# A change to a kernel

A Trainium2 kernel in raw Bass. Each change is traced through the code before it is run; then its result is given, and at the end why.

## The inputs

From the reference program:

~~~python
kernel_name = 'mk_seq_postln_d1_jaxref_r8_70a0e4'
~~~

The reference program's inputs, by name, type and shape:

~~~text
L0_attn_states: float32 [8, 256, 128]
L0_attn_Wq: float32 [128, 1024]
L0_attn_bq: float32 [1024]
L0_attn_Wk: float32 [128, 1024]
L0_attn_bk: float32 [1024]
L0_attn_Wv: float32 [128, 1024]
L0_attn_bv: float32 [1024]
L0_attn_Wo: float32 [1024, 128]
L0_attn_bo: float32 [128]
L0_ffn_centroids: float32 [8, 128]
L0_ffn_ln_g: float32 [8, 128]
L0_ffn_ln_b: float32 [8, 128]
L0_ffn_w1: float32 [8, 512, 128]
L0_ffn_b1: float32 [8, 512]
L0_ffn_w2: float32 [8, 128, 512]
L0_ffn_b2: float32 [8, 128]
~~~

## The kernel

This version passes the check below. Parts that the changes do not touch are left out, as marked.

~~~python
import math
from contextlib import ExitStack
import concourse.bass as bass
from concourse import mybir
from concourse.alu_op_type import AluOpType as ALU
ACT = mybir.ActivationFunctionType
AX = mybir.AxisListType
F32 = mybir.dt.float32
F32R = mybir.dt.float32r
BF16 = mybir.dt.bfloat16
F16 = mybir.dt.float16
I32 = mybir.dt.int32
U32 = mybir.dt.uint32
P = 128
EPS = 1e-5
BLOCK_TILES = 4
# ... lines 17 to 23 stand in the diff
VALUE_FACTOR = 4096.0
def value_units(k):
    if k < 0:
        return (0, 1)
    if k < 5:
        return ((2, 3), (4,), (5,), (6,), (7, 8))[k]
    return (k + 4,)
def bank_plan(groups):
    last = groups // 8 - 1
# ... lines 33 to 41 left out
def slot_plan(blocks):
    plan = {3: [("csum", 0, None)]}
    for b in range(blocks):
        for h in range(2):
            if b >= 1:
                plan.setdefault(8 * (b - 1) + 1 + h, []).append(("xT", b, h))
            plan.setdefault(8 * (b + 1) + 3 + h, []).append(("attn", b, h))
        plan.setdefault(8 * (b + 1) + 5, []).append(("aff", b, None))
# ... lines 50 to 56 stand in the diff
    E, F, _ = w1.shape
    N = B * S
    DH = 64
    C = HD // P
    BLOCKS = N // BLOCK
    FK = F // P
# ... lines 63 to 65 left out
    SLOTS = E * N + PAD_TILES * P
# ... lines 67 to 70 left out
    with ExitStack() as ctx:
        def sb(name, shape, dt=F32):
            return ctx.enter_context(nc.sbuf_tensor(name, shape, dt))
        def sem(name):
            return ctx.enter_context(nc.semaphore(name))
        ps_scores = ctx.enter_context(nc.psum_tensor("ps_scores", [P, 3, 512], F32))
        ps_ctx = ctx.enter_context(nc.psum_tensor("ps_ctx", [P, 2, 512], F32))
        ps_work = ctx.enter_context(nc.psum_tensor("ps_work", [P, WORK_BANKS, 512], F32))
        ps_proj = ctx.enter_context(nc.psum_tensor("ps_proj", [P, 512], F32))
        EX = BLOCK_TILES * DV
        beside = ps_ctx[:, :, EX:EX + P]
        beside_aff = ps_ctx[:, 0, EX + P:EX + P + BLOCK_TILES * E]
        beside_rank = ps_ctx[:, 1, EX + P:EX + P + BLOCK_TILES * E]
        ps_down = [ps_scores[:, 2, 0:D], ps_proj[:, 0:D]]
        ident = sb("ident", [P, P])
        before = sb("before", [P, P], BF16)
# ... lines 87 to 93 stand in the diff
        fill = sb("fill", [P, ROW])
        small_rows = sb("small_rows", [P, P])
        small = sb("small", [P, P])
        bv_parts = sb("bv_parts", [P, HD], F32R)
        b2_all = sb("b2_all", [P, E, D])
        x_all = sb("x_all", [P, N // P, D])
# ... lines 100 to 115 left out
        aT = sb("aT", [P, BLOCK])
        bv_row = sb("bv_row", [1, HD])
        y = sb("y", [P, BLOCK_TILES, D])
        stats = sb("stats", [P, BLOCK_TILES, 6])
        mv = sb("mv", [P, BLOCK_TILES, 2])
        squares = sb("squares", [P, 2, BLOCK_TILES, 1])
        roots = sb("roots", [P, 2, BLOCK_TILES, 1])
        rvar = sb("rvar", [P, BLOCK_TILES, 1])
# ... lines 124 to 139 stand in the diff
        seen = sb("seen", [P, E], BF16)
        block_sum = sb("block_sum", [P, E, 1])
        slot8 = sb("slot8", [P, BLOCK_TILES, E])
        slot8c = sb("slot8c", [P, BLOCK_TILES, E])
        slot_f = sb("slot_f", [P, BLOCK_TILES, 1])
        slot_i = sb("slot_i", [P, BLOCK_TILES], U32)
# ... lines 146 to 164 left out
        def over_weights(side, parts, width):
            at = taken[side]
            taken[side] += parts * width
            return free[side][:, at:taken[side]].rearrange("p (a d) -> p a d", a=parts)
        wst = over_weights(0, RING, WBC)
# ... lines 170 to 176 stand in the diff
        fz = over_weights(1, 2, D)
        sd3 = sb("sd3", [P, 2, 1])
# ... lines 179 to 191 left out
        bv_loaded = sem("bv_loaded")
        bv_cleared = sem("bv_cleared")
# ... lines 194 to 199 stand in the diff
        wk_split = sem("wk_split")
        wv_split = sem("wv_split")
# ... lines 202 to 204 left out
        dve_step = sem("dve_step")
# ... lines 206 to 216 left out
        beside_drained = sem("beside_drained")
        xT_split = sem("xT_split")
        yT_ready = sem("yT_ready")
        xsum_ready = sem("xsum_ready")
        aff_taken = sem("aff_taken")
        pay_ready = sem("pay_ready")
        cT_hi_ready = sem("cT_hi_ready")
        proj_filled = sem("proj_filled")
        proj_drained = sem("proj_drained")
# ... lines 226 to 229 left out
        top_ready = sem("top_ready")
        expneg_ready = sem("expneg_ready")
        chosen_ready = sem("chosen_ready")
        seen_ready = sem("seen_ready")
        slot_ready = sem("slot_ready")
        scatter_begun = sem("scatter_begun")
        scattered = sem("scattered")
# ... lines 237 to 239 left out
        slots_loaded = [sem(f"slots_loaded{n}") for n in range(LOADS)]
        wst_loaded = [sem(f"wst_loaded{n}") for n in range(RING)]
# ... lines 242 to 248 stand in the diff
        h_filled = sem("h_filled")
        hT_ready = sem("hT_ready")
# ... lines 251 to 253 left out
        stored = [sem(f"stored{n}") for n in range(LOADS)]
        GROUPS = 8 * BLOCKS
# ... lines 256 to 259 left out
        def work(kind, n):
            at = place_in_plan[(kind, n)]
# ... lines 262 to 265 left out
        def table_row(n, engine, most, tiles=TILES):
# ... lines 267 to 270 left out
        BQ, BK, BO, B1, LG, LB, CEN = 0, C, 2 * C, 2 * C + 1, 2 * C + 1 + E * FK, 2 * C + 1 + E * FK + E, 2 * C + 1 + E * FK + 2 * E
        SMALL = CEN + E
        N_SMALL = 5
        HALF = HD // 2
        block = ctx.enter_context(nc.Block())
        @block.sync
        def _(sp):
# ... lines 278 to 283 stand in the diff
                    if h == 0 and n == 1:
                        sp.dma_start(bv_row[:], bv.rearrange("(o n) -> o n", o=1)).then_inc(bv_loaded, 16)
            sp.dma_start(stage[:, 3 * HD:4 * HD].rearrange("p (c d) -> p c d", c=C),
                         Wo.rearrange("(c p) d -> p c d", p=P)).then_inc(wout_loaded, 16)
            sp.dma_start(x_all[:, BLOCK_TILES:, :], x_tiles[:, BLOCK_TILES:, :]).then_inc(x_loaded[1], 16)
            sp.wait_ge(exp_done, 2)
            sp.dma_start(w1n[:].rearrange("p (e k) d -> p e k d", e=E),
                         w1.rearrange("e (k p) d -> p e k d", p=P)).then_inc(wffn_loaded, 16)
            sp.dma_start(w2n[:], w2.rearrange("e d f -> d e f")).then_inc(wffn_loaded, 16)
            sp.dma_start(b2_all[:].rearrange("p e d -> p (e d)"),
                         b2.rearrange("e d -> (e d)").partition_broadcast(P)).then_inc(wffn_loaded, 16)
            sp.wait_ge(consts_ready, 1)
            tiles = SLOTS // P
            per = tiles // 4
            view = slots.rearrange("(n p) c -> p n c", p=P)
            for n in range(4):
                sp.dma_start(view[:, n * per:(n + 1) * per, :],
                             fill[:].unsqueeze(1).broadcast_to([P, per, ROW])).then_inc(slots_filled, 16)
            sp.wait_ge(table_ready, 1)
# ... lines 303 to 321 left out
        def _(pool):
            count = [0]
            def link(ins):
                count[0] += 1
                ins.then_inc(pool_step, 1)
                pool.wait_ge(pool_step, count[0])
            pool.memset(small_rows[:], 0.0).then_inc(memset_done, 1)
            link(pool.memset(ident[:], 0.0))
            pool.affine_select(out=ident[:], in_=ident[:], compare_op=ALU.not_equal, fill=1.0, base=0,
                               pattern=[[-1, P]], channel_multiplier=1).then_inc(ident_ready, 1)
            pool.memset(bv_parts[:].bitcast(F32), 0.0).then_inc(bv_cleared, 1)
            link(pool.memset(fill[:], 0.0))
            link(pool.iota(fill[:].bitcast(I32)[:, TOKEN:TOKEN + 1], pattern=[[0, 1]], base=N, channel_multiplier=1))
            pool.nop().then_inc(consts_ready, 1)
            link(pool.memset(ones[:], 1.0))
# ... lines 337 to 343 stand in the diff
            link(pool.memset(upto[:], 1.0))
            link(pool.affine_select(out=upto[:], in_=upto[:], compare_op=ALU.is_ge, fill=0.0, base=0,
                                    pattern=[[1, E], [-1, E]], channel_multiplier=0))
            link(pool.memset(v_hi[:, :, :, DH:DV], VALUE_FACTOR))
            link(pool.memset(log_factor[:], math.log(PROB_FACTOR)))
            link(pool.memset(pay[:], 0.0))
# ... lines 350 to 354 left out
            def mask(g, par):
                for part, (start, end, step) in enumerate(((0, 2 * BLOCK, S), (2 * BLOCK, 3 * BLOCK, P))):
                    pool.wait_ge(exp_done, 2 * g + part + 1)
                    v = probs[:, par, start:end].rearrange("p (n q) -> p n q", q=step)[:, :, 0:P]
                    pool.affine_select(out=v, in_=v, compare_op=ALU.is_ge, fill=0.0, base=0,
                                       pattern=[[0, 4], [1, P]], channel_multiplier=-1).then_inc(probs_masked, 1)
            def root(b):
                pool.wait_ge(var_ready, b + 1)
                pool.tensor_tensor(roots[:], squares[:], minus_half[:], ALU.pow).then_inc(rstd_ready, 1)
            def sum_xT(b):
                wait(pool, aff_taken, b)
                pool.wait_ge(xT_split, 2 * (b + 1))
                pool.tensor_tensor(yT[:], xT_hi[:, b % 2, :].bitcast(F32), xT_lo[:, b % 2, :].bitcast(F32),
                                   ALU.add).then_inc(xsum_ready, 1)
            def add_attn(b):
                pool.wait_ge(xsum_ready, b + 1)
                pool.wait_ge(proj_drained, b + 1)
                pool.tensor_tensor(yT[:], yT[:], aT[:], ALU.add).then_inc(yT_ready, 1)
            def scatter(b, t):
# ... lines 374 to 380 stand in the diff
            for k in range(GROUPS):
                i, s = k % 8, k // 8
# ... lines 383 to 385 left out
                if s >= 1 and i == 3:
                    add_attn(s - 1)
                if s >= 1 and i == 4:
                    root(s - 1)
                if s >= 2 and i < BLOCK_TILES:
# ... lines 391 to 397 stand in the diff
            for j in range(TILES):
                pool.wait_ge(fin_ready, j + 1)
                pool.indirect_dma_start(out_rows, bass.IndirectOffsetOnAxis(
                    ap=xg.bitcast(U32)[:, j % LOADS, TOKEN:TOKEN + 1], axis=0), fin[:, j % RING, :], None,
                    bounds_check=N - 1, oob_is_err=False).then_inc(stored[j % LOADS], 16)
            for q in range(LOADS):
                pool.wait_ge(stored[q], 16 * len(range(q, TILES, LOADS)))
        @block.scalar
        def _(act):
            def tanh_qk(g):
                for kind, dst, base in (("q", qT, BQ), ("k", kT, BK)):
                    b, n = work(kind, g)
                    act.wait_ge(work_filled[b], n)
                    act.activation(dst[:, g % 2, :], ps_work[:, b, :], ACT.Tanh,
                                   bias=small[:, base + g % 8:base + g % 8 + 1]).then_inc(work_drained[b], 1)
            def tanh_v(m):
# ... lines 414 to 416 left out
                act.activation(v32[:, m % 2, :], ps_work[:, b, :], ACT.Tanh).then_inc(work_drained[b], 1)
# ... lines 418 to 427 left out
            def high_ctx(g):
                b, n = work("ctxT", g)
                act.wait_ge(work_filled[b], n)
                act.copy(cT_hi[:, g % 2, :], ps_work[:, b, :]).then_inc(cT_hi_ready, 1)
            def tanh_out(b):
                act.wait_ge(proj_filled, b + 1)
                act.activation(aT[:], ps_proj[:], ACT.Tanh, bias=small[:, BO:BO + 1]).then_inc(proj_drained, 1)
            def exp_gate(blk):
                act.wait_ge(top_ready, blk + 1)
                act.activation(exp_neg[:], gate[:], ACT.Exp, scale=-1.0).then_inc(expneg_ready, 1)
            def high_weights(n, h):
                at = n * HD + h * HALF
                act.wait_ge(wqkv_loaded[n][h], 16)
                act.copy(w_hi[n][:, h * HALF:(h + 1) * HALF], stage[:, at:at + HALF]).then_inc(w_hi_ready[n][h], 1)
# ... lines 442 to 450 stand in the diff
            act.copy(small[:, 0:2 * C], ps_ctx[:, 0, 0:2 * C]).then_inc(small_ready, 1)
            high_weights(2, 0)
            act.wait_ge(small_ready, 1)
            tanh_qk(0)
            act.wait_ge(consts_ready, 2)
            for m in value_units(-1):
                tanh_v(m)
            high_weights(2, 1)
            act.wait_ge(small_turned, 2)
            act.copy(small[:, 2 * C:SMALL], ps_ctx[:, 1, 2 * C:SMALL]).then_inc(small_ready, 1)
            act.wait_ge(small_ready, 2)
            for k in range(GROUPS):
# ... lines 463 to 471 left out
                if k == GROUPS - 1:
                    high_probs(k)
                if k >= 2:
# ... lines 475 to 481 stand in the diff
                        tanh_v(m)
                if k == 0:
# ... lines 484 to 490 stand in the diff
                dst = wbv[:, n, 0:F] if n < E else w2T[:, (n - E) * F:(n - E + 1) * F]
# ... lines 492 to 502 stand in the diff
            act.wait_ge(scattered, 16 * BLOCKS * BLOCK_TILES)
            for j in range(RING):
                act.dma_start(xg[:, j, :], slots[bass.ds(first_rows[j], P), :]).then_inc(slots_loaded[j], 16)
            def relu(j):
                act.wait_ge(h_filled, j + 1)
                for k in range(FK):
                    act.activation(hT[:, j % 2, k * P:(k + 1) * P], ps_scores[:, j % 2, k * P:(k + 1) * P], ACT.Relu,
# ... lines 510 to 516 stand in the diff
            for j in range(TILES + 3):
                if j < TILES:
# ... lines 519 to 523 left out
        def _(dve):
            links = [0]
            def link(ins):
                links[0] += 1
                ins.then_inc(dve_step, 1)
                dve.wait_ge(dve_step, links[0])
            def low_weights(n, h):
                at = n * HD + h * HALF
                dve.wait_ge(w_hi_ready[n][h], 1)
                dve.tensor_tensor(w_lo[n][:, h * HALF:(h + 1) * HALF], stage[:, at:at + HALF],
                                  w_hi[n][:, h * HALF:(h + 1) * HALF],
                                  ALU.subtract).then_inc((wq_split, wk_split, wv_split)[n], 1)
            def split_bv(h):
                cols = slice(h * HALF, (h + 1) * HALF)
                link(dve.tensor_copy(bv_parts[0:1, cols], bv_row[:, cols]))
                dve.tensor_tensor(bv_parts[32:33, cols], bv_row[:, cols], bv_parts[0:1, cols],
                                  ALU.subtract).then_inc(bv_split, 1)
            def split_xT(blk, src, cols):
# ... lines 542 to 548 stand in the diff
                wait(dve, xsum_ready, blk - 1)
                hi, lo = (w[:, blk % 2, h * 2 * P:(h + 1) * 2 * P].rearrange("p (a c) -> p a c", a=2)
                          for w in (xT_hi, xT_lo))
                link(dve.tensor_copy(hi, src))
                dve.tensor_tensor(lo, src, hi, ALU.subtract).then_inc(beside_drained, 1)
                dve.sem_inc(xT_split, 1)
            def normalise(g):
# ... lines 556 to 558 left out
                dve.tensor_tensor(ctxn[:, g % 2].rearrange("p t h d -> p h t d"), c[:, :, :, 0:DH],
                                  rden[:].broadcast_to([P, 2, BLOCK_TILES, DH]), ALU.mult).then_inc(ctx_normed, 1)
            def low_probs(g, part):
                cols = (slice(0, 2 * BLOCK), slice(2 * BLOCK, 3 * BLOCK))[part]
                dve.wait_ge(p_hi_ready, 2 * g + part + 1)
                dve.tensor_tensor(p_lo[:, g % 2, cols], probs[:, g % 2, cols], p_hi[:, g % 2, cols],
                                  ALU.subtract).then_inc(probs_ready, 1)
            def split_v(m):
# ... lines 567 to 569 left out
                src, hi = v32[:, m % 2, :].rearrange("p (h d) -> p h d", d=DH), v_hi[:, t, heads, 0:DH]
                link(dve.tensor_scalar(hi, src, VALUE_FACTOR, None, ALU.mult))
                dve.scalar_tensor_tensor(out=v_lo[:, t, heads, :], in0=src, scalar=VALUE_FACTOR, in1=hi,
                                         op0=ALU.mult, op1=ALU.subtract).then_inc(v_split, 1)
            def low_ctx(g):
                b, n = work("ctxT", g)
                dve.wait_ge(cT_hi_ready, g + 1)
                dve.tensor_tensor(cT_lo[:, g % 2, :], ps_work[:, b, :], cT_hi[:, g % 2, :],
                                  ALU.subtract).then_inc(work_drained[b], 1)
            def stats_of(tiles):
                for t in tiles:
                    last = dve.bn_stats(stats[:, t, :], y[:, t, :])
                return last
            def moments():
                for t in range(BLOCK_TILES):
                    last = dve.bn_aggr(mv[:, t, :], stats[:, t, :])
                link(last)
                var = mv[:, :, 1:2]
                link(dve.tensor_scalar(squares[:, 0], var, EPS, None, ALU.add))
                dve.reciprocal(rvar[:], squares[:, 0])
# ... lines 590 to 597 stand in the diff
                dve.sem_inc(beside_drained, 1)
# ... lines 599 to 647 stand in the diff
            def take_ranks_beside(blk):
                add_region(beside_rank)
                dve.sem_inc(beside_drained, 1)
            def take_ranks(blk):
                b, n = work("rank", blk)
                dve.wait_ge(work_filled[b], n)
                add_region(ps_work[:, b, 0:BLOCK_TILES * E])
                dve.sem_inc(work_drained[b], 1)
            def place(blk):
# ... lines 657 to 659 left out
                dve.tensor_copy(pay[:].bitcast(I32)[:, :, TOKEN:TOKEN + 1], token_f[:]).then_inc(pay_ready, 1)
                dve.tensor_scalar(token_f[:], token_f[:], float(BLOCK), None, ALU.add)
            def place_slots(blk):
                link(dve.tensor_tensor(slot8c[:], slot8[:], chosen[:], ALU.mult))
                link(dve.tensor_reduce(slot_f[:], slot8c[:], AX.X, ALU.add))
                dve.tensor_copy(slot_i[:].unsqueeze(2), slot_f[:]).then_inc(slot_ready, 1)
# ... lines 666 to 672 stand in the diff
            dve.wait_ge(bv_cleared, 1)
# ... lines 674 to 682 stand in the diff
            dve.memset(seen[:], 0.0).then_inc(seen_ready, 1)
            def drain_beside(k):
                for kind, b, h in slots_of.get(k, ()):
                    if kind == "xT":
                        split_xT_beside(b, h)
# ... lines 688 to 694 stand in the diff
                        take_ranks_beside(b)
            dve.wait_ge(x_loaded[1], 16)
            for k in range(GROUPS):
# ... lines 698 to 713 left out
                if k == 1:
                    dve.wait_ge(wout_hi_ready, 1)
                    dve.tensor_tensor(w_lo[3][:], stage[:, 3 * HD:4 * HD], w_hi[3][:], ALU.subtract).then_inc(wout_split, 1)
# ... lines 717 to 721 left out
                if s >= 1 and i == (6 if s == BLOCKS - 1 else 7):
                    place(s - 1)
                    place_slots(s - 1)
            low_ctx(GROUPS - 2)
            normalise(GROUPS - 1)
            low_ctx(GROUPS - 1)
            wbv = wb[:].rearrange("p (e c) -> p e c", e=E)
# ... lines 729 to 742 stand in the diff
            link(dve.tensor_tensor(over[:], n_e[:].unsqueeze(2).broadcast_to([P, E, 16]),
                                   thresholds[:].unsqueeze(1).broadcast_to([P, E, 16]), ALU.is_gt))
            link(dve.tensor_reduce(tiles_e[:].unsqueeze(2), over[:], AX.X, ALU.add))
            dve.tensor_scalar(jump[:], tiles_e[:], -float(P), float(N), ALU.mult, ALU.add)
            link(dve.tensor_tensor(ends8[:], upto[:], tiles_e[:].unsqueeze(1).broadcast_to([P, E, E]), ALU.mult))
            link(dve.tensor_reduce(ends[:].unsqueeze(2), ends8[:], AX.X, ALU.add))
            link(dve.tensor_tensor(past[:], tile_ids[:].unsqueeze(2).broadcast_to([P, TILES, E]),
                                   ends[:].unsqueeze(1).broadcast_to([P, TILES, E]), ALU.is_ge))
            dve.tensor_scalar(row_of[:], tile_ids[:], float(P), None, ALU.mult)
            link(dve.tensor_tensor(past_t[:], past[:], jump[:].unsqueeze(1).broadcast_to([P, TILES, E]), ALU.mult))
            dve.tensor_reduce(exp_of[:].unsqueeze(2), past[:], AX.X, ALU.add)
            link(dve.tensor_reduce(skipped[:].unsqueeze(2), past_t[:], AX.X, ALU.add))
# ... lines 755 to 765 stand in the diff
                dve.wait_ge(wst_loaded[j % RING], 16 * (j // RING + 1))
                dve.tensor_scalar(hin[:, p, :], ps_work[:, p, 0:P], w[:, F + FK:F + FK + 1],
                                  w[:, F + FK + 1:F + FK + 2], ALU.mult, ALU.add).then_inc(hin_ready, 1)
            dve.wait_ge(table_ready, 1)
            experts = table_row(0, mybir.EngineType.DVE, E - 1)
            def add_b2(j):
                e = experts[j]
                dve.wait_ge(f_filled, j + 1)
                dve.tensor_tensor(fy[:, j % 2, :], ps_down[j % 2],
                                  b2_all[:].rearrange("p e d -> p (e d)")[:, bass.ds(e * D, D)],
                                  ALU.add).then_inc(f_drained, 1)
            def residual(j):
                dve.wait_ge(f_drained, j + 1)
                dve.wait_ge(twice_ready, j + 1)
                dve.scalar_tensor_tensor(out=fz[:, j % 2, :], in0=fy[:, j % 2, :],
                                         scalar=xg[:, j % LOADS, ALPHA:ALPHA + 1], in1=xx[:, j % RING, :],
                                         op0=ALU.mult, op1=ALU.add).then_inc(fz_ready, 1)
# ... lines 783 to 788 left out
            def inverse_out(j):
                dve.wait_ge(sdout_ready, j + 1)
                dve.reciprocal(rs3[:, j % 2, :], sd3[:, j % 2, :]).then_inc(rs3_ready, 1)
            def norm_out(j):
                p = j % 2
                dve.wait_ge(rs3_ready, j + 1)
                if j >= RING:
                    dve.wait_ge(stored[(j - RING) % LOADS], 16 * ((j - RING) // LOADS + 1))
# ... lines 797 to 803 stand in the diff
        @block.tensor
        def _(pe):
# ... lines 806 to 812 left out
            def transposes(b, tiles):
                for t in range(BLOCK_TILES):
                    last = pe.transpose(ps_work[:, b, t * P:(t + 1) * P], tiles[t], ident[:])
                last.then_inc(work_filled[b], 1)
            def product3(o, lhs, rhs, start=True, stop=True):
                pe.matmul(o, lhs[0], rhs[0], start=start, stop=False)
                pe.matmul(o, lhs[0], rhs[1], start=False, stop=False)
                return pe.matmul(o, lhs[1], rhs[0], start=False, stop=stop)
# ... lines 821 to 827 stand in the diff
                    pe.wait_ge(xT_split, 2 * (blk + 1))
                for w, kind in enumerate(("q", "k")):
# ... lines 830 to 835 left out
            def project_v(m):
                blk, t, half = m // 8, m % 4, m % 8 // 4
                if m in (0, 4):
                    pe.wait_ge(wv_split, 1 + half)
                    pe.wait_ge(bv_split, 1 + half)
                if m == 0:
                    pe.wait_ge(consts_ready, 2)
                if m % 8 == 0:
                    pe.wait_ge(xT_split, 2 * (blk + 1))
                b = fill_work("v", m)
                toks, cols = slice(t * P, (t + 1) * P), slice(half * 512, (half + 1) * 512)
                pe.matmul(ps_work[:, b, :], ones_rows[:], bv_parts[:, cols], start=True, stop=False)
                product3(ps_work[:, b, :], (xT_hi[:, blk % 2, toks], xT_lo[:, blk % 2, toks]),
                         (w_hi[2][:, cols], w_lo[2][:, cols]), start=False).then_inc(work_filled[b], 1)
            def scores(g):
                drained("k", g)
                par = g % 2
                def second_tile(hh, bb):
                    rows, o, at = slice(hh * DH, (hh + 1) * DH), bb * S + P, hh * S + bb * P
# ... lines 855 to 869 left out
            def contexts(g):
                pair, par = g % 8, g % 2
                if pair % 4 == 0:
                    pe.wait_ge(v_split, g // 4 * 4 + 4)
                pe.wait_ge(probs_ready, 2 * (g + 1))
                wait(pe, beside_drained, slots_before[g + 1])
                wait(pe, ctx_normed, g)
                for bb in range(2):
                    for hh in range(2):
                        h = 2 * pair + hh
                        first, second = hh * BLOCK + bb * S, 2 * BLOCK + hh * S + bb * P
                        for qt, kt, at in ((0, 0, first), (1, 0, first + P), (1, 1, second)):
                            cols, tok = slice(at, at + P), 2 * bb + kt
                            o = ps_ctx[:, hh, (2 * bb + qt) * DV:(2 * bb + qt + 1) * DV]
                            pe.matmul(o, p_hi[:, par, cols], v_hi[:, tok, h, :], start=(kt == 0), stop=False)
                            pe.matmul(o[:, 0:DH], p_hi[:, par, cols], v_lo[:, tok, h, :], start=False, stop=False)
                            last = pe.matmul(o, p_lo[:, par, cols], v_hi[:, tok, h, :], start=False,
                                             stop=(kt == qt))
                for kind, b, h in slots_of.get(g + 1, ()):
                    last = write_beside(kind, b, h)
                last.then_inc(ctx_ready, 1)
# ... lines 891 to 894 left out
            def project_out(g):
                blk, c = g // 8, g % 8
                if g == 0:
                    pe.wait_ge(wout_split, 1)
                if c == 0:
                    wait(pe, proj_drained, blk)
                drained("ctxT", g)
                cols = slice(c * P, (c + 1) * P)
                last = product3(ps_proj[:], (w_hi[3][:, cols], w_lo[3][:, cols]),
                                (cT_hi[:, g % 2, :], cT_lo[:, g % 2, :]), start=(c == 0), stop=(c == C - 1))
                if c == C - 1:
                    last.then_inc(proj_filled, 1)
            def two_beside(tiles):
                for n, tile in enumerate(tiles):
                    last = pe.transpose(beside[:, n, :], tile, ident[:])
# ... lines 910 to 926 left out
            def affinities(o):
                for t in range(BLOCK_TILES):
                    last = pe.matmul(o[:, t * E:(t + 1) * E], yT[:, t * P:(t + 1) * P], cenT[:], start=True, stop=True)
                return last
            def ranks(o):
                pe.matmul(o, before[:], chosen[:].rearrange("p t e -> p (t e)"), start=True, stop=False)
                pe.matmul(o, ones[:], seen[:].unsqueeze(1).broadcast_to([P, BLOCK_TILES, E]), start=False, stop=False)
                for t in range(BLOCK_TILES - 1):
                    later = BLOCK_TILES - 1 - t
                    last = pe.matmul(o[:, (t + 1) * E:], ones[:], chosen[:, t:t + 1, :].broadcast_to([P, later, E]),
                                     start=False, stop=(later == 1))
                return last
            def turn_attn(blk):
                pe.wait_ge(proj_drained, blk + 1)
                b = fill_work("attn", blk)
                transposes(b, [aT[:, t * P:(t + 1) * P] for t in range(BLOCK_TILES)])
            def last_affinities(blk):
                pe.wait_ge(yT_ready, blk + 1)
                b = fill_work("aff", blk)
                affinities(ps_work[:, b, 0:BLOCK_TILES * E]).then_inc(work_filled[b], 1)
            def last_ranks(blk):
                pe.wait_ge(chosen_ready, blk + 1)
                pe.wait_ge(seen_ready, blk + 1)
                b = fill_work("rank", blk)
                ranks(ps_work[:, b, 0:BLOCK_TILES * E]).then_inc(work_filled[b], 1)
            pe.wait_ge(ident_ready, 1)
            for n in range(WARM_MATMULS):
                pe.matmul(ps_scores[:, 0, 0:P], ident[:], ident[:], start=True, stop=True)
# ... lines 955 to 965 stand in the diff
                if k + 1 < GROUPS:
                    project_qk(k + 1)
                if k >= 1:
                    if k == 1:
                        pe.wait_ge(small_ready, 2)
                    contexts(k - 1)
# ... lines 972 to 978 left out
            def turn_weights(n):
                pe.wait_ge(exp_done, 2 * GROUPS)
                if n >= 3:
                    pe.wait_ge(turn_drained, n - 2)
                for k in range(FK):
                    src = w1n[:, n * FK + k, :] if n < E else w2n[:, n - E, k * P:(k + 1) * P]
# ... lines 985 to 1004 stand in the diff
            pe.matmul(ps_work[:, b, 0:E], ones[:], seen[:], start=True, stop=False)
# ... lines 1006 to 1018 stand in the diff
                    pe.wait_ge(hT_ready, FK * (j - 1))
                for k in range(FK):
                    last = pe.matmul(ps_scores[:, j % 2, k * P:(k + 1) * P], wst[:, j % RING, k * P:(k + 1) * P],
                                     hin[:, j % 2, :], start=True, stop=True)
                last.then_inc(h_filled, 1)
            def down(j):
                e = experts[j]
                pe.wait_ge(hT_ready, FK * (j + 1))
                if j >= 2:
                    pe.wait_ge(f_drained, j - 1)
                for k in range(FK):
                    last = pe.matmul(ps_down[j % 2], hT[:, j % 2, k * P:(k + 1) * P],
                                     w2T[:, bass.ds(e * F + k * P, D)], start=(k == 0), stop=(k == FK - 1))
                last.then_inc(f_filled, 1)
# ... lines 1033 to 1064 left out
~~~

## The check

Each version is built for the chip and then run in the instruction-level simulator with its race detector on. The run must end, and the outputs must be finite and agree with the reference within bounds. A version can fail by a data race, a semaphore race, a deadlock, NaN or inf, wrong values, a read of memory that it has not written, or a refusal by the build. The simulator fills memory that was never written with NaN and refuses most reads of bytes that still belong to an earlier tile. The race detector takes semaphore waits and drains, with what follows from them, as order. Queue order serves between TensorE's matmuls and transposes, except in the row-tile case below; on another engine it does not order a compute instruction's write after an earlier compute instruction's read, whatever the distance. It also counts as data races, when nothing orders them, two engines on one PSUM bank and 32-partition quadrant, reads included; two matmuls from different row tiles of one tiling mode into one bank and quadrant; and two Pool instructions in which different Q7 cores both read or both write the same 16 partitions, the cores being counted from each operand's start partition. A wait on an engine's compute instruction covers its earlier compute instructions. Most reads of SBUF or PSUM bytes last written under another tensor's name are refused, padding included.

## Change 1, to the kernel above

~~~diff
--- before.py
+++ after.py
@@ -17,7 +17,7 @@
 BLOCK = BLOCK_TILES * P
 PAD_TILES = 8
 ROW = P + 4
-ALPHA, TOKEN, RSTD = P, P + 1, P + 2
+ALPHA, TOKEN, BACK = P, P + 1, P + 2
 LOADS = 12
 RING = 4
 PROB_FACTOR = 16.0
@@ -50,7 +50,8 @@
         plan.setdefault(8 * (b + 1) + (6 if b == blocks - 2 else 7), []).append(("rank", b, None))
     return {k: v for k, v in plan.items() if k < 8 * blocks}
 WORK_BANKS = 2
-WARM_MATMULS = 14
+WARM_MATMULS = 8
+KEEP_WARM = 6
 def attention_moe(nc, x, Wq, bq, Wk, bk, Wv, bv, Wo, bo, cen, ln_g, ln_b, w1, b1, w2, b2, out):
     B, S, D = x.shape
     HD = Wq.shape[1]
@@ -87,7 +88,7 @@
         ones = sb("ones", [P, P], BF16)
         ones_rows = sb("ones_rows", [P, P], F32R)
         region = sb("region", [P, E])
-        expert_ids = sb("expert_ids", [P, E])
+        ids_below = sb("ids_below", [P, E])
         thresholds = sb("thresholds", [P, 16])
         upto = sb("upto", [P, E, E])
         tile_ids = sb("tile_ids", [P, TILES])
@@ -124,16 +125,16 @@
         inner = sb("inner", [P, BLOCK_TILES, 1])
         minus_half = sb("minus_half", [P, 2, BLOCK_TILES, 1])
         ones32 = sb("ones32", [P, P])
-        csum = sb("csum", [P, E])
-        mean_part = sb("mean_part", [P, BLOCK_TILES, E])
         gate = sb("gate", [P, BLOCK_TILES, 1])
+        both = sb("both", [P, BLOCK_TILES, 1])
         pay = sb("pay", [P, BLOCK_TILES, ROW])
         yT = sb("yT", [P, BLOCK])
         cenT = sb("cenT", [P, E])
         aff = sb("aff", [P, BLOCK_TILES, E])
-        top = sb("top", [P, BLOCK_TILES, 8])
-        top_at = sb("top_at", [P, BLOCK_TILES, 8], U32)
-        top_f = sb("top_f", [P, BLOCK_TILES, 1])
+        top = sb("top", [P, BLOCK_TILES, 1])
+        best = sb("best", [P, BLOCK_TILES, E])
+        best_id = sb("best_id", [P, BLOCK_TILES, E])
+        first = sb("first", [P, BLOCK_TILES, 1])
         exp_neg = sb("exp_neg", [P, BLOCK_TILES, 1])
         exp_one = sb("exp_one", [P, BLOCK_TILES, 1])
         chosen = sb("chosen", [P, BLOCK_TILES, E], BF16)
@@ -170,7 +171,6 @@
         xx = over_weights(0, RING, D)
         fin = over_weights(0, RING, D)
         xg = over_weights(1, LOADS, ROW)
-        nrm = over_weights(1, 2, D)
         hin = over_weights(1, 2, P)
         hT = over_weights(1, 2, FK * P)
         fy = over_weights(1, 2, D)
@@ -194,6 +194,7 @@
         small_loaded = sem("small_loaded")
         wffn_loaded = sem("wffn_loaded")
         small_turned = sem("small_turned")
+        first_x_turned = sem("first_x_turned")
         small_ready = sem("small_ready")
         slots_filled = sem("slots_filled")
         wq_split = sem("wq_split")
@@ -242,7 +243,6 @@
         fz_ready = sem("fz_ready")
         st3_ready = sem("st3_ready")
         rs3_ready = sem("rs3_ready")
-        nrm_ready = sem("nrm_ready")
         twice_ready = sem("twice_ready")
         nT_filled = sem("nT_filled")
         hin_ready = sem("hin_ready")
@@ -278,6 +278,11 @@
             x_tiles = x_rows.rearrange("(t p) d -> p t d", p=P)
             sp.dma_start(x_all[:, 0:BLOCK_TILES, :], x_tiles[:, 0:BLOCK_TILES, :]).then_inc(x_loaded[0], 16)
             for h in range(2):
+                if h == 1:
+                    sp.wait_ge(memset_done, 1)
+                    for row, n, src in ((BO, 1, bo.rearrange("(c p) -> c p", p=P)), (B1, E * FK, b1.rearrange("e (k p) -> (e k) p", p=P)),
+                                        (LG, E, ln_g), (LB, E, ln_b), (CEN, E, cen)):
+                        sp.dma_start(small_rows[row:row + n, :], src).then_inc(small_loaded, 16)
                 for n, w in enumerate((Wq, Wk, Wv)):
                     at = n * HD + h * HALF
                     sp.dma_start(stage[:, at:at + HALF], w[:, h * HALF:(h + 1) * HALF]).then_inc(wqkv_loaded[n][h], 16)
@@ -337,7 +342,7 @@
             link(pool.affine_select(out=before[:], in_=ones[:], compare_op=ALU.is_gt, fill=0.0, base=0,
                                     pattern=[[1, P]], channel_multiplier=-1))
             pool.iota(region[:], pattern=[[N, E]], base=0, channel_multiplier=0, allow_small_or_imprecise_dtypes=True)
-            pool.iota(expert_ids[:], pattern=[[1, E]], base=0, channel_multiplier=0, allow_small_or_imprecise_dtypes=True)
+            pool.iota(ids_below[:], pattern=[[1, E]], base=-E, channel_multiplier=0, allow_small_or_imprecise_dtypes=True)
             pool.iota(thresholds[:], pattern=[[P, 16]], base=0, channel_multiplier=0, allow_small_or_imprecise_dtypes=True)
             pool.iota(tile_ids[:], pattern=[[1, TILES]], base=0, channel_multiplier=0, allow_small_or_imprecise_dtypes=True)
             pool.iota(token_f[:], pattern=[[P, BLOCK_TILES]], base=0, channel_multiplier=1, allow_small_or_imprecise_dtypes=True)
@@ -374,7 +379,7 @@
                 if b == 0 and t == 0:
                     pool.wait_ge(slots_filled, 64)
                 pool.wait_ge(slot_ready, b + 1)
-                pool.wait_ge(pay_ready, b + 1)
+                pool.wait_ge(pay_ready, b + 1 + (b == BLOCKS - 1 and t >= 2))
                 pool.indirect_dma_start(slots, bass.IndirectOffsetOnAxis(ap=slot_i[:, t:t + 1], axis=0),
                                         pay[:, t, :], None, bounds_check=SLOTS - 1,
                                         oob_is_err=False).then_inc(scattered, 16)
@@ -391,7 +396,6 @@
                     scatter(s - 2, i)
             for t in range(BLOCK_TILES):
                 scatter(BLOCKS - 2, t)
-            add_attn(BLOCKS - 1)
             root(BLOCKS - 1)
             for t in range(BLOCK_TILES):
                 scatter(BLOCKS - 1, t)
@@ -442,9 +446,6 @@
             act.wait_ge(memset_done, 1)
             act.dma_start(small_rows[BQ:BQ + C, :], bq.rearrange("(c p) -> c p", p=P)).then_inc(qk_bias_loaded, 16)
             act.dma_start(small_rows[BK:BK + C, :], bk.rearrange("(c p) -> c p", p=P)).then_inc(qk_bias_loaded, 16)
-            for row, n, src in ((BO, 1, bo.rearrange("(c p) -> c p", p=P)), (B1, E * FK, b1.rearrange("e (k p) -> (e k) p", p=P)),
-                                (LG, E, ln_g), (LB, E, ln_b), (CEN, E, cen)):
-                act.dma_start(small_rows[row:row + n, :], src).then_inc(small_loaded, 16)
             high_weights(0, 0)
             high_weights(1, 0)
             act.wait_ge(small_turned, 1)
@@ -475,7 +476,7 @@
                     high_ctx(k - 2)
                 if k < GROUPS - 1:
                     high_probs(k)
-                if s >= 1 and i == (5 if s == BLOCKS - 1 else 6):
+                if s >= 1 and i == 6:
                     exp_gate(s - 1)
                 for m in value_units(k):
                     if m < GROUPS:
@@ -484,7 +485,6 @@
                     high_weights(0, 1)
                     high_weights(1, 1)
             high_ctx(GROUPS - 2)
-            high_ctx(GROUPS - 1)
             wbv = wb[:].rearrange("p (e c) -> p e c", e=E)
             def drain_turned(n):
                 act.wait_ge(turned, n + 1)
@@ -492,11 +492,13 @@
                 act.copy(dst, ps_scores[:, n % 3, :]).then_inc(turn_drained, 1)
             for n in range(2):
                 drain_turned(n)
+            high_ctx(GROUPS - 1)
+            drain_turned(2)
             tanh_out(BLOCKS - 1)
-            for n in range(2, 10):
+            for n in range(3, 11):
                 drain_turned(n)
             exp_gate(BLOCKS - 1)
-            for n in range(10, 16):
+            for n in range(11, 16):
                 drain_turned(n)
             act.wait_ge(table_ready, 1)
             first_rows = table_row(1, mybir.EngineType.Activation, SLOTS - P, RING)
@@ -510,7 +512,8 @@
                                    bias=wst[:, j % RING, F + k:F + k + 1]).then_inc(hT_ready, 1)
             def twice(j):
                 act.wait_ge(slots_loaded[j % LOADS], 16 * (j // LOADS + 1))
-                act.mul(xx[:, j % RING, :], xg[:, j % LOADS, 0:D], 2.0).then_inc(twice_ready, 1)
+                act.mul(xx[:, j % RING, :], xg[:, j % LOADS, 0:D],
+                        xg[:, j % LOADS, BACK:BACK + 1]).then_inc(twice_ready, 1)
             def deviation(j):
                 act.wait_ge(mvout_ready, j + 1)
                 act.activation(sd3[:, j % 2, :], mv3[:, j % 2, 1:2], ACT.Sqrt, bias=eps[:]).then_inc(sdout_ready, 1)
@@ -542,7 +545,7 @@
                 link(dve.tensor_copy(xT_hi[:, blk % 2, cols], src))
                 return dve.tensor_tensor(xT_lo[:, blk % 2, cols], src, xT_hi[:, blk % 2, cols], ALU.subtract)
             def split_first_xT():
-                dve.wait_ge(small_turned, 1)
+                dve.wait_ge(first_x_turned, 1)
                 split_xT(0, ps_proj[:], slice(0, BLOCK)).then_inc(xT_split, 2)
             def split_xT_beside(blk, h):
                 src = beside
@@ -590,8 +593,6 @@
                 link(dve.scalar_tensor_tensor(out=inner[:], in0=squares[:, 0], scalar=EPS, in1=var, op0=ALU.mult,
                                               op1=ALU.add))
                 dve.tensor_tensor(squares[:, 1], inner[:], rvar[:], ALU.mult).then_inc(var_ready, 1)
-                link(dve.tensor_tensor(mean_part[:], mv[:, :, 0:1].broadcast_to([P, BLOCK_TILES, E]),
-                                       csum[:].unsqueeze(1).broadcast_to([P, BLOCK_TILES, E]), ALU.mult))
             def residual_beside(blk, h):
                 at = blk * BLOCK_TILES + 2 * h
                 link(dve.tensor_tensor(y[:, 2 * h:2 * h + 2, :], beside, x_all[:, at:at + 2, :], ALU.add))
@@ -599,49 +600,51 @@
                 link(stats_of((2 * h, 2 * h + 1)))
                 if h == 1:
                     moments()
-            def residual_1(blk):
+            def last_residual():
+                blk = BLOCKS - 1
                 b, n = work("attn", blk)
                 dve.wait_ge(work_filled[b], n)
                 dve.tensor_tensor(y[:].rearrange("p t d -> p (t d)"), ps_work[:, b, :],
                                   x_all[:, blk * BLOCK_TILES:(blk + 1) * BLOCK_TILES, :].rearrange("p t d -> p (t d)"),
                                   ALU.add).then_inc(work_drained[b], 1)
                 dve.wait_ge(work_drained[b], n)
-                link(stats_of(range(BLOCK_TILES)))
-                moments()
             def layer_norm_1(blk):
                 dve.wait_ge(rstd_ready, blk + 1)
                 wait(dve, scattered, 16 * BLOCK_TILES * blk)
-                for t in range(BLOCK_TILES):
-                    dve.tensor_scalar(pay[:, t, 0:D], y[:, t, :], mv[:, t, 0:1], roots[:, 0, t, :],
-                                      ALU.subtract, ALU.mult)
-                dve.tensor_copy(pay[:, :, RSTD:RSTD + 1], roots[:, 1])
-            def take_csum():
-                link(dve.tensor_copy(csum[:], beside_aff[:, 0:E]))
-                dve.sem_inc(beside_drained, 1)
-            def subtract_mean(src):
-                link(dve.tensor_tensor(aff[:], src.rearrange("p (t e) -> p t e", e=E), mean_part[:], ALU.subtract))
+                link(dve.tensor_tensor(both[:], roots[:, 0], roots[:, 1], ALU.mult))
+                normed_rows(range(BLOCK_TILES))
+                way_back()
+            def normed_rows(tiles):
+                for t in tiles:
+                    last = dve.tensor_scalar(pay[:, t, 0:D], y[:, t, :], mv[:, t, 0:1], both[:, t, :],
+                                             ALU.subtract, ALU.mult)
+                return last
+            def way_back():
+                dve.scalar_tensor_tensor(out=pay[:, :, BACK:BACK + 1], in0=squares[:, 1], scalar=2.0, in1=roots[:, 1],
+                                         op0=ALU.mult, op1=ALU.mult)
+            def centre_centroids():
+                dve.scalar_tensor_tensor(out=cenT[:], in0=beside_aff[:, 0:E], scalar=-1.0 / D, in1=cenT[:],
+                                         op0=ALU.mult, op1=ALU.add).then_inc(beside_drained, 1)
             def take_aff_beside(blk):
-                subtract_mean(beside_aff)
+                link(dve.tensor_copy(aff[:], beside_aff.rearrange("p (t e) -> p t e", e=E)))
                 dve.sem_inc(beside_drained, 1)
                 dve.sem_inc(aff_taken, 1)
+            def choose(blk):
+                link(dve.tensor_reduce(top[:], aff[:], AX.X, ALU.max))
+                link(dve.tensor_tensor(best[:], aff[:], top[:].broadcast_to([P, BLOCK_TILES, E]), ALU.is_ge))
+                link(dve.tensor_tensor(best_id[:], best[:], ids_below[:].unsqueeze(1).broadcast_to([P, BLOCK_TILES, E]),
+                                       ALU.mult))
+                link(dve.tensor_reduce(first[:], best_id[:], AX.X, ALU.min))
+                dve.tensor_tensor(chosen[:], ids_below[:].unsqueeze(1).broadcast_to([P, BLOCK_TILES, E]),
+                                  first[:].broadcast_to([P, BLOCK_TILES, E]), ALU.is_equal).then_inc(chosen_ready, 1)
             def take_aff(blk):
                 b, n = work("aff", blk)
                 dve.wait_ge(work_filled[b], n)
-                subtract_mean(ps_work[:, b, 0:BLOCK_TILES * E])
+                link(dve.tensor_copy(aff[:], ps_work[:, b, 0:BLOCK_TILES * E].rearrange("p (t e) -> p t e", e=E)))
                 dve.sem_inc(work_drained[b], 1)
-            def choose(blk):
-                for t in range(BLOCK_TILES):
-                    last = dve.max(top[:, t, :], aff[:, t, :])
-                link(last)
-                for t in range(BLOCK_TILES):
-                    last = dve.max_index(top_at[:, t, :], top[:, t, :], aff[:, t, :])
-                link(last)
-                link(dve.tensor_copy(top_f[:], top_at[:, :, 0:1]))
-                dve.tensor_tensor(chosen[:], expert_ids[:].unsqueeze(1).broadcast_to([P, BLOCK_TILES, E]),
-                                  top_f[:].broadcast_to([P, BLOCK_TILES, E]), ALU.is_equal).then_inc(chosen_ready, 1)
             def scale_gate(blk):
                 dve.wait_ge(rstd_ready, blk + 1)
-                dve.tensor_tensor(gate[:], top[:, :, 0:1], roots[:, 0], ALU.mult).then_inc(top_ready, 1)
+                dve.tensor_tensor(gate[:], top[:], roots[:, 0], ALU.mult).then_inc(top_ready, 1)
             def add_region(src):
                 link(dve.tensor_tensor(slot8[:], src.rearrange("p (t e) -> p t e", e=E),
                                        region[:].unsqueeze(1).broadcast_to([P, BLOCK_TILES, E]), ALU.add))
@@ -666,7 +669,6 @@
                 if blk < BLOCKS - 1:
                     link(dve.tensor_reduce(block_sum[:], chosen[:].rearrange("p t e -> p e t"), AX.X, ALU.add))
                     dve.tensor_tensor(seen[:].unsqueeze(2), seen[:].unsqueeze(2), block_sum[:], ALU.add).then_inc(seen_ready, 1)
-            dve.wait_ge(small_ready, 1)
             split_first_xT()
             low_weights(0, 0)
             low_weights(1, 0)
@@ -674,9 +676,9 @@
             dve.wait_ge(bv_loaded, 16)
             split_bv(0)
             low_weights(2, 0)
-            split_bv(1)
             for m in value_units(-1):
                 split_v(m)
+            split_bv(1)
             low_weights(2, 1)
             dve.wait_ge(small_ready, 2)
             dve.tensor_copy(cenT[:], small[:, CEN:CEN + E])
@@ -688,7 +690,7 @@
                     elif kind == "attn":
                         residual_beside(b, h)
                     elif kind == "csum":
-                        take_csum()
+                        centre_centroids()
                     elif kind == "aff":
                         take_aff_beside(b)
                     else:
@@ -729,14 +731,23 @@
             dve.tensor_copy(wbv[:, :, F:F + FK], small[:, B1:B1 + E * FK].rearrange("p (e k) -> p e k", e=E))
             dve.tensor_copy(wbv[:, :, F + FK:F + FK + 1], small[:, LG:LG + E].unsqueeze(2))
             dve.tensor_copy(wbv[:, :, F + FK + 1:F + FK + 2], small[:, LB:LB + E].unsqueeze(2))
-            residual_1(BLOCKS - 1)
+            dve.wait_ge(xsum_ready, BLOCKS)
+            dve.wait_ge(proj_drained, BLOCKS)
+            dve.tensor_tensor(yT[:], yT[:], aT[:], ALU.add).then_inc(yT_ready, 1)
+            last_residual()
             take_aff(BLOCKS - 1)
             choose(BLOCKS - 1)
-            layer_norm_1(BLOCKS - 1)
+            link(stats_of(range(BLOCK_TILES)))
+            moments()
+            take_ranks(BLOCKS - 1)
+            dve.wait_ge(scattered, 16 * BLOCK_TILES * (BLOCKS - 1))
+            place_slots(BLOCKS - 1)
             scale_gate(BLOCKS - 1)
-            take_ranks(BLOCKS - 1)
-            place_slots(BLOCKS - 1)
+            link(dve.tensor_tensor(both[:], roots[:, 0], roots[:, 1], ALU.mult))
+            normed_rows((0, 1))
+            way_back()
             place(BLOCKS - 1)
+            normed_rows((2, 3)).then_inc(pay_ready, 1)
             b, n = work("count", 0)
             dve.wait_ge(work_filled[b], n)
             link(dve.tensor_copy(n_e[:], ps_work[:, b, 0:E]))
@@ -755,11 +766,6 @@
             dve.tensor_scalar(table[:, 0, 0:TILES], exp_of[:], float(E - 1), None, ALU.min)
             link(dve.tensor_tensor(table[:, 1, 0:TILES], row_of[:], skipped[:], ALU.add))
             dve.sem_inc(table_ready, 1)
-            def norm_in(j):
-                q = j % LOADS
-                dve.wait_ge(slots_loaded[q], 16 * (j // LOADS + 1))
-                dve.tensor_scalar(nrm[:, j % 2, :], xg[:, q, 0:D], xg[:, q, RSTD:RSTD + 1], None,
-                                  ALU.mult).then_inc(nrm_ready, 1)
             def scale_in(j):
                 p, w = j % 2, wst[:, j % RING, :]
                 dve.wait_ge(nT_filled, j + 1)
@@ -797,7 +803,7 @@
                 dve.tensor_scalar(fin[:, j % RING, :], fz[:, p, :], mv3[:, p, 0:1], rs3[:, p, :], ALU.subtract,
                                   ALU.mult).then_inc(fin_ready, 1)
             for j in range(-2, TILES + 3):
-                for stage_of, at in ((scale_in, j + 1), (norm_in, j + 2), (add_b2, j - 2), (inverse_out, j - 3),
+                for stage_of, at in ((scale_in, j + 1), (add_b2, j - 2), (inverse_out, j - 3),
                                      (residual, j - 2), (norm_out, j - 3), (stats_out, j - 2), (moments_out, j - 2)):
                     if 0 <= at < TILES:
                         stage_of(at)
@@ -821,7 +827,8 @@
             def turn_first_x():
                 pe.wait_ge(x_loaded[0], 16)
                 for t in range(BLOCK_TILES):
-                    pe.transpose(ps_proj[:, t * P:(t + 1) * P], x_all[:, t, :], ident[:])
+                    last = pe.transpose(ps_proj[:, t * P:(t + 1) * P], x_all[:, t, :], ident[:])
+                last.then_inc(first_x_turned, 1)
             def project_qk(g):
                 blk, i = g // 8, g % 8
                 if i == 0:
@@ -955,11 +962,13 @@
             turn_first_x()
             pe.wait_ge(qk_bias_loaded, 32)
             pe.transpose(ps_ctx[:, 0, 0:2 * C], small_rows[0:2 * C, :], ident[0:2 * C, 0:2 * C]).then_inc(small_turned, 1)
+            for n in range(KEEP_WARM):
+                pe.matmul(ps_scores[:, 0, 0:P], ident[:], ident[:], start=True, stop=True)
             project_qk(0)
+            for m in value_units(-1):
+                project_v(m)
             pe.wait_ge(small_loaded, 16 * N_SMALL)
             pe.transpose(ps_ctx[:, 1, 0:P], small_rows[:], ident[:]).then_inc(small_turned, 1)
-            for m in value_units(-1):
-                project_v(m)
             for k in range(GROUPS):
                 i, s = k % 8, k // 8
                 scores(k)
@@ -985,20 +994,21 @@
                     last = pe.transpose(ps_scores[:, n % 3, k * P:(k + 1) * P], src, ident[:])
                 last.then_inc(turned, 1)
             turn_ctx(GROUPS - 2)
-            project_out(GROUPS - 3)
-            contexts(GROUPS - 1)
             pe.wait_ge(wffn_loaded, 48)
             for n in range(0, 3):
                 turn_weights(n)
+            contexts(GROUPS - 1)
+            project_out(GROUPS - 3)
             turn_ctx(GROUPS - 1)
             project_out(GROUPS - 2)
+            turn_weights(3)
             project_out(GROUPS - 1)
-            turn_weights(3)
-            turn_attn(BLOCKS - 1)
             for n in range(4, 6):
                 turn_weights(n)
+            turn_attn(BLOCKS - 1)
+            turn_weights(6)
             last_affinities(BLOCKS - 1)
-            for n in range(6, 10):
+            for n in range(7, 9):
                 turn_weights(n)
             last_ranks(BLOCKS - 1)
             b = fill_work("count", 0)
@@ -1006,13 +1016,13 @@
             for t in range(BLOCK_TILES):
                 last = pe.matmul(ps_work[:, b, 0:E], ones[:], chosen[:, t, :], start=False, stop=(t == BLOCK_TILES - 1))
             last.then_inc(work_filled[b], 1)
-            for n in range(10, 16):
+            for n in range(9, 16):
                 turn_weights(n)
             def turn_n(j):
-                pe.wait_ge(nrm_ready, j + 1)
+                pe.wait_ge(slots_loaded[j % LOADS], 16 * (j // LOADS + 1))
                 if j >= 2:
                     pe.wait_ge(hin_ready, j - 1)
-                pe.transpose(ps_work[:, j % 2, 0:P], nrm[:, j % 2, :], ident[:]).then_inc(nT_filled, 1)
+                pe.transpose(ps_work[:, j % 2, 0:P], xg[:, j % LOADS, 0:D], ident[:]).then_inc(nT_filled, 1)
             def up(j):
                 pe.wait_ge(hin_ready, j + 1)
                 if j >= 2:
~~~

### Trace

1. Hunks in order.
- Column 130 of a row is renamed BACK. WARM_MATMULS goes 14 to 8, and KEEP_WARM = 6 is new.
- `ids_below` replaces `expert_ids`. `csum`, `mean_part`, `top_at`, `top_f` go; `both`, `best`, `best_id`, `first` come; `top` shrinks to [P,4,1].
- `nrm` and `nrm_ready` go; `first_x_turned` comes.
- Five small_rows DMAs move from ACT to SP.
- Pool: the iota base is -E, the last scatters wait for a higher `pay_ready`, and the last add_attn goes.
- ACT: exp_gate always runs at i = 6, the tail is reordered, and twice takes a pointer scale.
- DVE: first xT wait, mean handling, cenT update, choose, way_back, startup order, tail order, and norm_in removed.
- PE: first_x_turned, six warm matmuls, the small_rows transpose after project_v, tail reorder, and turn_n reading xg.

2. Startup DMAs. SP waits `memset_done, 1` before writing rows 16 upward, so the memset is ordered. The first PE transpose reads only rows 0:2C, which are disjoint. The second waits `small_loaded, 16 * N_SMALL` = 80, and five DMAs give 80. No cycle: SP depends only on a Pool memset.

3. Startup PE and ACT. PE now does project_qk(0), project_v(0), project_v(1), then the transpose into ps_ctx bank 1. ACT does tanh_qk(0), tanh_v(0), tanh_v(1), high_weights(2,1), then waits `small_turned, 2`. Does any tanh need that second transpose? tanh_qk needs `small_ready` 1, from the first transpose. DVE splits v 0 and 1, then split_bv(1), low_weights(2,1), `small_ready, 2`. project_v(0) needs wv_split 1 and bv_split 1, both made before split_v(0); m = 1 is still half 0. The second bv half goes to columns 512 upward, while PE reads 0:512. No cycle and no overlap.

4. First xT. `last.then_inc(first_x_turned, 1)` sits on the fourth transpose, and matmuls complete in program order, so DVE reads a finished ps_proj. Dropping the wait on `small_ready, 1` removes nothing DVE read. KEEP_WARM writes ps_scores bank 0, which no other engine reads before scores(0).

5. cenT. DVE copies cenT from small; the csum slot is 3, written inside contexts(2). Then `out=cenT, in0=beside_aff[:, 0:E], scalar=-1.0 / D, in1=cenT`. The old code subtracted mean·csum, so csum is the plain sum; y·(cen − csum/D) = y·cen − mean·csum, the same value. PE's read of cenT precedes the ctx_ready that DVE needs for this bank. The first affinities are slot 13, whose contexts wait for a beside_drained that counts this instruction's increment. One increment replaces one. There is one PSUM tensor input, which is legal.

6. choose. aff [P,4,8] reduces to top [P,4,1]. best is 0 or 1, and best_id is -8..-1 or 0, so the minimum is the lowest best index. `is_equal` against ids_below marks exactly one expert. Each step before the `is_equal` is linked.

7. Normalisation. roots[0] = (var+eps)^-½ and roots[1] = squares1^-½. The row becomes (y−mean)·r0·r1, what nrm used to be. BACK = 2·squares1·r1 = 2/r1, so xx = 2·(y−mean)·r0 as before. Padding rows hold zeros in `fill`, so xx is 0 and finite. `act.mul` with a [P,1] operand is a scale pointer, which the Trainium skill's ScalarE page allows. Whether this helper accepts an AP is not printed.

8. New DVE reads of squares[:,1] in way_back: can the next moments overwrite them? place_slots follows with linked instructions, and a wait covers earlier ones. Pool's later write of roots follows var_ready, beyond those links. The removed mean_part link leaves no unlinked reader: layer_norm_1 goes through var_ready and rstd_ready first.

9. Tail, PE against ACT (GROUPS = 8·BLOCKS). PE: turn_ctx(G-2), weights 0,1,2, contexts(G-1), project_out(G-3), turn_ctx(G-1), project_out(G-2), weights 3, project_out(G-1), weights 4,5, attn, 6, aff, 7,8, ranks, count, 9..15. ACT: high_ctx(G-2), drains 0,1, high_ctx(G-1), drain 2, tanh_out, drains 3..10, exp_gate, 11..15. Weights 5 needs turn_drained 3, reached before tanh_out, and tanh_out needs project_out(G-1), issued before weights 4. Weights 6 needs 4, given by drain 3 after tanh_out. Weights 8 needs 6. Drains 9 and 10 need PE past ranks and count, which need chosen from DVE; choose comes before DVE waits for exp_gate. No cycle.

10. Tail buffers. Weights 0..2 write ps_scores after `exp_done, 2 * GROUPS`, so the last exp reads are finished. high_ctx(G-1) overwrites the cT_hi parity that project_out(G-3) reads; it waits on turn_ctx(G-1), which PE issues after that product. The work order stays ctxT, attn, aff, rank, count. The allocation of wb and w2T is in left-out lines; nothing printed puts them over the context operands.

11. yT for the last block. DVE waits `xsum_ready, BLOCKS` and `proj_drained, BLOCKS`, then adds in place. Two engines now increment yT_ready. Can DVE's meet the wait for value BLOCKS-1? Pool's last sum waits for aff_taken, which follows PE's use of that earlier value; xsum_ready follows it. The increments are ordered.

12. DVE tail. choose, stats, moments (var_ready), then take_ranks. Pool, after scatter(BLOCKS-2), runs root. DVE waits `scattered, 16 * BLOCK_TILES * (BLOCKS - 1)` before place_slots, protecting slot_i and pay. scale_gate waits for rstd_ready, then ACT's exp_gate serves place. place gives pay_ready BLOCKS with rows 0,1, BACK and TOKEN written; `normed_rows((2, 3)).then_inc` gives BLOCKS+1. Scatters t = 0,1 read tiles disjoint from 2,3; t ≥ 2 wait for the higher value. Counts agree.

13. exp_gate at i = 6 in the last loop block: DVE's place is also at i = 6. ACT's printed needs before it are high_ctx(k-2) and high_probs(k), neither dependent on place. DVE's exact order in left-out lines is unseen; nothing printed closes a loop.

14. turn_n reads xg directly. `pe.wait_ge(slots_loaded[j % LOADS], 16 * (j // LOADS + 1))` orders the load. For j = 1 the count bank is also safe: slots_loaded follows table_ready, which follows the n_e copy. From j = 2 `hin_ready, j - 1` frees the bank. For j = 12, slot 0 is refilled; the refill's own wait is left out, but stored(0) follows fin, down, up, hin and hence the PE transpose. Removing nrm only shifts the overlay down.

15. Weighing: no fault found. The riskiest new access is PE's transpose of xg, closed by the slots_loaded wait on load and by the store chain on reuse. Next are the split pay_ready counts, closed by the second increment. The remaining doubt is the left-out refill and wb allocation. The forecast is a pass.

Verdict before the run: it passes the check (chance of passing: 85 in 100).

### Result

The version passed the check. It also gave the right result on a Trainium2 chip.

## Why change 1 passed

A near version failed with a data race:

~~~text
RaceCondition: Single-core race (core 0)
WRITE(slot_i) without proper synchronization with prior op READ(slot_i) that updates scattered to 144, but this WRITE only waited on scattered >= 128.
Prior Instruction I-701 :  PL DMACopy out=[dt.float32@slots_set:[[132, 17408], [1, 132]]] in=[dt.float32@pay_set:[[528, 128], [1, 132]], dt.uint32@slot_i_set:[[4, 128], [1, 1]], R[Pool_val_17407_699]] queue=qPoolDynamic mode=Copy oob_is_err=False cce_op=AluOpType.bypass single_packet=False ant_dge_precooked=False  update:S[scattered]+=16
[cut]
~~~

From that version to this one:

~~~diff
--- before.py
+++ after.py
@@ -741,6 +741,6 @@
             moments()
             take_ranks(BLOCKS - 1)
+            dve.wait_ge(scattered, 16 * BLOCK_TILES * (BLOCKS - 1))
             place_slots(BLOCKS - 1)
-            dve.wait_ge(scattered, 16 * BLOCK_TILES * (BLOCKS - 1))
             scale_gate(BLOCKS - 1)
             link(dve.tensor_tensor(both[:], roots[:, 0], roots[:, 1], ALU.mult))
~~~

The riskiest place is the reordered DVE tail. `place_slots(BLOCKS - 1)` now runs before any row of the last block is normalised, and it rewrites `slot_i` while Pool may still be issuing `scatter(BLOCKS - 2, t)`, whose DMAs read `slot_i`. The line `dve.wait_ge(scattered, 16 * BLOCK_TILES * (BLOCKS - 1))` ahead of it holds the write back.

The near version had that wait after `place_slots`. The newest wait then in force was that of `layer_norm_1(BLOCKS - 2)`. The message's 128 = 16·4·2 fits this with BLOCKS = 4 (inferred). Updating `scattered` to 144 makes I-701 the ninth scatter, the first of block 2. The moved wait asks for 16·4·3 = 192, all twelve scatters.

Before the change, `layer_norm_1(BLOCKS - 1)`, with its own `scattered` wait, stood ahead of `place_slots`. The same wait also covers the `pay` rewrites. The normalised values of tiles 2 and 3 are written after `place`, and the scatters for t ≥ 2 wait for one more `pay_ready`.

The rule comes from the message and a skill page: a DMA's reads are known to be finished at its full completion count.

The trace in hindsight. The forecast was right. Step 12 decided it: it places the `scattered` wait before `place_slots` and says it protects "slot_i and pay". It quotes the count's expression but does not compare it with the earlier wait; with BLOCKS = 4 that is 192 against the 128 already awaited.



Step 15 names the transpose of `xg` as the riskiest access, while the near run broke on `slot_i`.

Steps 5 (`write_beside`), 10 (allocation of `wb` and `w2T`), 13 (DVE loop order) and 14 (refill of slot 0) rested partly on left-out lines. The pass settles these for the simulator, and the build settles step 7's doubt about `act.mul` with an AP. The correct chip result agrees, though one run proves no ordering.

To carry over. When a tail is reordered so that an index buffer is rewritten earlier, check that the wait for the completion count of every indirect DMA still reading it stands before the write, and compute which count the earlier waits already guarantee.
